# A change to a kernel

A Trainium2 kernel in raw Bass. Each change is traced through the code before it is run; then its result is given, and at the end why.

## The inputs

The reference program's inputs, by name, type and shape:

~~~text
x: float32 [4, 2048, 512]
ctx_1024: float32 [4, 77, 512]
g_xattn: float32 [1]
g_ffn: float32 [1]
L0_ffn_W: float32 [512, 512]
L0_ffn_b: float32 [512]
L0_ffn_lora_down: float32 [4, 100]
L0_ffn_lora_up: float32 [50, 4]
L0_ffn_down_aux: float32 [100, 512]
L0_ffn_up_aux: float32 [512, 50]
~~~

## The kernel

This version passes the check below. Parts that the changes do not touch are left out, as marked.

~~~python
from contextlib import ExitStack
import concourse.bass as bass
from concourse import mybir
F32 = mybir.dt.float32
F32R = mybir.dt.float32r
ALU = mybir.AluOpType
ACT = mybir.ActivationFunctionType
AX = mybir.AxisListType
P = 128
EPS = 1e-5
XRING = 8
UNIT = 2
ORING = 4
TRING = 4
YRING = 3
def build_kernel(nc, x, xt_in, ctx_in, W, b, low_in, low_out, out):
    B, S, D = x.shape
    V = ctx_in.shape[1]
    LR = low_in.shape[1] - D
    U = low_out.shape[0]
    LQ = 32
    KC = D // P
    TB = S // P
    T = B * TB
    HB = XRING
    STATS, ROWS, CENTRE, TURN, PRODUCT, TAKE, SWITCH = HB, HB + 1, HB + 2, HB + 3, HB + 4, HB + 5, 2 * HB - 1
    H = D // 2
    VP = V + 1
    Q = P // 2
    R = VP - Q
    K0 = 96 + R
    DMAS = 5
    FIRST = DMAS + 1
    TAIL = 48
    PACK = (VP, V + TAIL, 2 * V - TAIL)
    BY = 16
    assert TB == 2 * HB and VP + R <= 96 and D == 512 and B == 4 and TAIL % BY == 0 and V <= PACK[2] <= PACK[1] <= P
    x_units = x.rearrange("b (u p n) d -> (b u) p n d", p=P, n=UNIT)
    out_units = out.rearrange("b (u p n) d -> (b u) p n d", p=P, n=UNIT)
    with ExitStack() as stack:
        def sb(name, shape, dt=F32):
            return stack.enter_context(nc.sbuf_tensor(name, shape, dt))
        def ps(name, shape, dt=F32):
            return stack.enter_context(nc.psum_tensor(name, shape, dt))
        def sem(name):
            return stack.enter_context(nc.semaphore(name))
        ident = sb("ident", [P, P])
        b_row = sb("b_row", [P, D])
        tg = sb("tg", [P, 2])
        tg_row = sb("tg_row", [P, 1])
        half_neg = sb("half_neg", [P, 2])
        eps = sb("eps", [P, 2])
        bias_g = sb("bias_g", [P, D])
        low_in_sb = sb("low_in_sb", [low_in.shape[0], LR + D])
        low_out_sb = sb("low_out_sb", [U, LR + D])
        up_st = sb("up_st", [LR, D], F32R)
        dn_st = sb("dn_st", [LR, D], F32R)
        w_all = sb("w_all", [P, 2 + KC * D])
        w_part = w_all[:, 2:2 + KC * D].rearrange("p (c o i) -> p c o i", c=KC, o=KC)
        wc = sb("wc", [P, KC, 2, D + VP], F32R)
        c_rows = sb("c_rows", [P, D])
        c_bn = sb("c_bn", [P, 6])
        c_mv = sb("c_mv", [P, 2])
        c_cent = sb("c_cent", [P, D])
        ct = sb("ct", [P, 2, 2, KC, P], F32R)
        v_hi = sb("v_hi", [P, 2 * D], F32R)
        v_lo = sb("v_lo", [P, 2 * D], F32R)
        stacks = sb("stacks", [P, 2, 2, 2 * D], F32R)
        x_sb = sb("x_sb", [P, XRING, D])
        xt_raw = sb("xt_raw", [P, XRING // UNIT, UNIT, KC, P])
        xT = sb("xT", [P, TRING, 2, KC, P], F32R)
        bn = sb("bn", [P, 2, 6])
        stat = sb("stat", [P, 4, 3])
        stat_eps = sb("stat_eps", [P, 4, 2])
        rs = sb("rs", [P, 4, 2])
        s_max = sb("s_max", [P, 2])
        neg_max = sb("neg_max", [P, 2])
        expd = sb("expd", [P, 2, Q + V - 1])
        e_sum = sb("e_sum", [P, 2])
        e_inv = sb("e_inv", [P, 2])
        p_ext = sb("p_ext", [P, 2, 1 + 2 * V])
        pT = sb("pT", [P, 2, 2, P], F32R)
        x1 = sb("x1", [P, 2, D])
        x1_sum = sb("x1_sum", [P, 2])
        x1_nmean = sb("x1_nmean", [P, 2])
        squares = sb("squares", [P, 2, D])
        x1_bias = sb("x1_bias", [P, 4, D])
        o_sb = sb("o_sb", [P, ORING, D])
        y_ps = ps("y_ps", [P, YRING, 2, D])
        a_ps = ps("a_ps", [P, D])
        c_ps = ps("c_ps", [P, D])
        ct_all = c_ps[:, :].rearrange("p (c v) -> p c v", c=KC)
        def ct_ps(n):
            return ct_all[:, :, 0:PACK[n]]
        def ct_part(n, part):
            return ct[:, n % 2, part, :, 0:PACK[n]]
        def y_half(k, h):
            return y_ps[:, k % YRING, h, :]
        def y_both(k):
            return y_ps[:, k % YRING, :, 0:H]
        def scores(k):
            return y_half(k, 1)[:, H:H + V]
        def p_transposed(k):
            if k >= T - 2:
                return c_ps[:, (k - T + 2) * P:(k - T + 3) * P]
            return y_half(k, 0)[:, H:H + P]
        def twice(k):
            e = expd[:, k % 2, 0:1]
            return bass.AP(tensor=e.tensor, offset=e.offset, ap=[e.ap[0], [Q - 1, 2], [1, V]])
        def cw_ps(n):
            return a_ps[0:VP, :] if n == 0 else c_ps[0:PACK[n], :]
        def up_bank():
            return y_ps[0:LR, 0, 0, :]
        def w_bank(c):
            return y_ps[:, 1 + c // 2, c % 2, :]
        ld_x = [sem(f"ld_x{i}") for i in range(XRING // UNIT)]
        st_o = [sem(f"st_o{i}") for i in range(ORING // UNIT)]
        ld_w = [sem(f"ld_w{i}") for i in range(KC)]
        ld_b, ld_in, ld_out, ld_ctx = (sem(n) for n in ("ld_b", "ld_in", "ld_out", "ld_ctx"))
        zeroed, ident_ok, tg_ok, biasg_ok = (sem(n) for n in ("zeroed", "ident_ok", "tg_ok", "biasg_ok"))
# ... lines 121 to 125 left out
        c_cols, cw_mm, v_hi_ok, v_lo_ok = (sem(n) for n in ("c_cols", "cw_mm", "v_hi_ok", "v_lo_ok"))
        stacked = [sem(f"stacked{i}") for i in range(2)]
        ld_xt = [sem(f"ld_xt{i}") for i in range(XRING // UNIT)]
        xh_ready, xl_ready, x_done = (sem(n) for n in ("xh_ready", "xl_ready", "x_done"))
        bn_ok, mv_ready, rs_own, rs_ready = (sem(n) for n in ("bn_ok", "mv_ready", "rs_own", "rs_ready"))
        max_own, nmax_ready, exp_done, inv_ready, p_ready = (
            sem(n) for n in ("max_own", "nmax_ready", "exp_done", "inv_ready", "p_ready"))
        expd_ok, x0_hi, first_hi, first_lo = (sem(n) for n in ("expd_ok", "x0_hi", "first_hi", "first_lo"))
        s_ready, pt_ready, pT_hi, pT_lo, a_ready, y_ready = (
            sem(n) for n in ("s_ready", "pt_ready", "pT_hi", "pT_lo", "a_ready", "y_ready"))
        last_x1b_ready = sem("last_x1b_ready")
        x1_ready, nmean_ready, var1_ready, x1b_ready, out_ready = (
            sem(n) for n in ("x1_ready", "nmean_ready", "var1_ready", "x1b_ready", "out_ready"))
        def all_tiles(step, prep, until=T + 1):
            for t in range(until):
                step(t, t)
                if t % TB >= HB and t < T - 2 * TB:
                    prep(t // TB + 1, t % TB)
        def switches(t, k):
            return t % TB == k and t < T - TB
        def packs(t, k):
            return t % TB == k and t < T - 2 * TB
        def columns_done(n):
            return 2 * n + 2 + (2 if n >= 2 else 0)
        def real(t):
            return 0 <= t < T
        def first(t, n):
            return t < n
        def x_landed(eng, t, k):
            eng.wait_ge(ld_x[k % XRING // UNIT], 16 * (unit_turn(t, k, XRING) + 1))
        def xt_landed(eng, t, k):
            if t == 0:
                eng.wait_ge(ld_first_xt, 16)
            else:
                eng.wait_ge(ld_xt[k % XRING // UNIT], 16 * (unit_turn(t, k, XRING) + 1))
        def stack_landed(n):
            return 16 * (FIRST, DMAS + 2, FIRST + 3 + DMAS + 1, 2 * DMAS + 2)[n]
        def unit_turn(t, k, ring):
            return t // ring
# ... lines 165 to 169 left out
        def _(sp):
# ... lines 171 to 185 left out
            def stack_hi(n, at, cols):
                lead = 1 if n else 0
                copy(n, slice(lead, VP), 0, v_hi, at, cols)
                copy(n, slice(96, K0), 0, v_hi, at + Q - lead, cols)
                copy(n, slice(lead, Q), 1, v_hi, at, cols)
            def stack_lo(n, at, cols):
                lead = 1 if n else 0
                copy(n, slice(VP, VP + R), 0, v_lo, at + Q - lead, cols)
                copy(n, slice(Q + lead, P), 1, v_lo, at, cols)
# ... lines 195 to 222 left out
            def unit(u):
                o, i, later = u % (ORING // UNIT), u % (XRING // UNIT), u + XRING // UNIT
                sp.wait_ge(out_ready, UNIT * u + UNIT)
                sp.dma_start(out_units[u].rearrange("p n d -> p (n d)"),
                             o_sb[:, UNIT * o:UNIT * o + UNIT, :].rearrange("p n d -> p (n d)")).then_inc(st_o[o], 16)
                if later < T // UNIT:
                    load_x(later, i)
                    sp.wait_ge(xl_ready, UNIT * u + UNIT)
                    load_xt(later, i)
# ... lines 232 to 252 left out
            NU = TB // UNIT
            for u in range(B * NU - 1):
                n, k = u // NU, u % NU
                if n < 2 and k == 1:
                    sp.wait_ge(v_lo_ok, 2 * n + 2)
                    load_ctx(n + 1)
                if n == 0 and k == 0:
# ... lines 260 to 264 left out
                if n == 1 and k == 1:
                    sp.wait_ge(y_ready, TB)
                    stack_head(2)
                if n == 1 and k == NU - 2:
                    rows_cast(2)
                    stack_rest(2)
                if n == 2 and k == 1:
                    sp.wait_ge(y_ready, 2 * TB)
                    stack_hi(3, V - TAIL, slice(0, 2 * D))
                    stack_lo(3, V - TAIL, slice(0, 2 * D))
                unit(u)
            for n in range(UNIT):
                t = T - UNIT + n
                sp.wait_ge(out_ready, t + 1)
                sp.dma_start(out_units[T // UNIT - 1][:, n, :], o_sb[:, t % ORING, :]).then_inc(st_o[-1], 16)
            for i, s in enumerate(st_o):
                sp.wait_ge(s, 16 * (T // ORING) + (16 * (UNIT - 1) if i == len(st_o) - 1 else 0))
        @block.gpsimd
        def _(pool):
            pool.memset(ident[:, :], 0.0).then_inc(ident_ok, 1)
            pool.memset(half_neg[:, :], -0.5).then_inc(ident_ok, 1)
            pool.memset(eps[:, :], EPS).then_inc(ident_ok, 1)
            pool.wait_ge(ident_ok, 3)
            pool.affine_select(out=ident[:, :], in_=ident[:, :], compare_op=ALU.not_equal, fill=1.0,
                               base=0, pattern=[[-1, P]], channel_multiplier=1).then_inc(ident_ok, 1)
            pool.memset(c_rows[0:1, :], 0.0).then_inc(row0_ok, 1)
            pool.memset(stacks[:, :, 0, :].bitcast(F32), 0.0).then_inc(zeroed, 1)
            pool.memset(wc[:, :, :, D + V:D + VP].bitcast(F32), 0.0).then_inc(zeroed, 1)
            def x_lo(t, k):
                if t == 0:
                    pool.wait_ge(x0_hi, 1)
                else:
                    pool.wait_ge(xh_ready, t)
                pool.tensor_tensor(xT[:, k % TRING, 1, :, :], xt_raw[:, k % XRING // UNIT, k % UNIT, :, :],
                                   xT[:, k % TRING, 0, :, :].bitcast(F32), ALU.subtract).then_inc(xl_ready, 1)
            def step(t, k):
                if real(t - 1) and real(t):
                    j, q = (k - 1) % 2, (k - 1) % 4
                    if first(t - 1, 1):
                        pool.wait_ge(biasg_ok, 1)
                    pool.wait_ge(x1_ready, t)
                    if not first(t, 5):
                        pool.wait_ge(out_ready, t - 4)
                    pool.tensor_tensor(x1_bias[:, q, :], x1[:, j, :], bias_g[:, :], ALU.add).then_inc(x1b_ready, 1)
                if not real(t):
                    if real(t + 2):
                        x_lo(t + 2, k + 2)
                q, a, b = (k + 2) % 4, 0 if real(t + 2) else 1, 2 if real(t - 1) else 1
                if real(t - 1):
                    pool.wait_ge(var1_ready, t)
                if real(t + 2):
                    pool.wait_ge(mv_ready, t + 3)
                pool.tensor_tensor(stat_eps[:, q, a:b], stat[:, q, 1 + a:1 + b], eps[:, a:b], ALU.add).then_inc(rs_own, 1)
                pool.wait_ge(rs_own, t + 3)
                pool.tensor_tensor(rs[:, q, a:b], stat_eps[:, q, a:b], half_neg[:, a:b], ALU.pow).then_inc(rs_ready, 1)
                if real(t) and real(t + 2):
                    x_lo(t + 2, k + 2)
            def prep(n, k):
                pass
            xt_landed(pool, 0, 0)
            pool.tensor_copy(xT[:, 0, 0, :, :], xt_raw[:, 0, 0, :, :]).then_inc(x0_hi, 1)
            for k in (-2, -1):
                step(k, k)
            pool.wait_ge(ld_b, 16)
            pool.tensor_scalar(bias_g[:, :], b_row[:, 0:D], tg[:, 1:2], None, ALU.mult).then_inc(biasg_ok, 1)
            all_tiles(step, prep)
        @block.scalar
        def _(act):
            act.dma_start(c_rows[1:VP, :], ctx_in[0]).then_inc(ld_ctx, 16)
            act.dma_start(low_out_sb[:, :], low_out).then_inc(ld_out, 16)
            load_w(act, 1)
            act.dma_start(xt_raw[:, 0, 0, :, :].rearrange("p c r -> p (c r)"), xt_in[0, :, 0:D]).then_inc(ld_first_xt, 16)
            def ctx_rows_hi(n):
                act.wait_ge(ld_ctx, 32 * n + 16)
                if n == 0:
                    act.wait_ge(row0_ok, 1)
                    act.wait_ge(tg_ok, 1)
                else:
                    act.wait_ge(stacked[(n - 1) % 2], stack_landed(n - 1))
                if n == 2:
                    act.wait_ge(stacked[0], 16 * (FIRST + 3))
                act.activation(v_hi[0:PACK[n], 0:D], c_rows[0:PACK[n], :], ACT.Copy, scale=tg[0:PACK[n], 0:1]).then_inc(v_hi_ok, 1)
            def ctx_product_hi(n):
                act.wait_ge(cw_mm, n + 1)
                act.activation(v_hi[0:PACK[n], D:2 * D], cw_ps(n), ACT.Copy, scale=tg[0:PACK[n], 0:1]).then_inc(v_hi_ok, 1)
            def prep(n, k):
                if k == TURN:
                    act.wait_ge(c_tr, n + 1)
                    act.activation(ct_part(n, 0), ct_ps(n), ACT.Copy).then_inc(ct_hi_ok, 1)
            def ctx_columns(n):
                act.wait_ge(s_ready, TB * n)
                act.wait_ge(ct_lo_ok, min(n, 2) + 1)
                for part in range(2):
                    if n == 2:
                        act.activation(wc[:, :, part, D:D + TAIL], ct[:, 1, part, :, V:V + TAIL].bitcast(F32), ACT.Copy)\
                            .then_inc(c_cols, 1)
                        act.activation(wc[:, :, part, D + TAIL:D + V], ct[:, 0, part, :, 0:V - TAIL].bitcast(F32), ACT.Copy)\
                            .then_inc(c_cols, 1)
                    else:
                        at = 0 if n == 1 else V - TAIL
                        act.activation(wc[:, :, part, D:D + V], ct[:, n % 2 if n == 1 else 0, part, :, at:at + V].bitcast(F32),
                                       ACT.Copy).then_inc(c_cols, 1)
            def x_hi(t, k):
                xt_landed(act, t, k)
                if not first(t, TRING):
                    act.wait_ge(x_done, t - TRING + 1)
                act.activation(xT[:, k % TRING, 0, :, :], xt_raw[:, k % XRING // UNIT, k % UNIT, :, :], ACT.Copy)\
                    .then_inc(xh_ready, 1)
            def p_hi(t, k):
                act.wait_ge(pt_ready, t + 1)
                act.activation(pT[0:96, k % 2, 0, :], p_transposed(k)[0:96, :], ACT.Copy).then_inc(pT_hi, 1)
                act.activation(pT[Q:P, k % 2, 1, :], p_transposed(k)[0:Q, :], ACT.Copy).then_inc(pT_hi, 1)
            def exponents(t, k):
                j = k % 2
                act.wait_ge(nmax_ready, t + 1)
                if first(t, 1):
                    act.wait_ge(expd_ok, 1)
                act.activation(expd[:, j, 0:V], scores(k), ACT.Exp, bias=neg_max[:, j:j + 1],
                               scale=rs[:, k % 4, 0:1], accum_out=e_sum[:, j:j + 1]).then_inc(exp_done, 1)
            def probabilities(t, k):
                j = k % 2
                act.wait_ge(inv_ready, t + 1)
                act.activation(p_ext[:, j, 1:1 + 2 * V].rearrange("p (a v) -> p a v", a=2), twice(k), ACT.Copy,
                               scale=e_inv[:, j:j + 1]).then_inc(p_ready, 1)
            def variance(t, k):
                s = (k + 3) % 4
                act.wait_ge(nmean_ready, t + 1)
                act.activation(squares[:, k % 2, :], x1[:, k % 2, :], ACT.Square, bias=x1_nmean[:, k % 2:k % 2 + 1],
                               scale=D ** -0.5, accum_out=stat[:, s, 2:3]).then_inc(var1_ready, 1)
            def first_product_hi():
                act.wait_ge(cw_mm, 1)
                act.wait_ge(zeroed, 1)
                act.wait_ge(row_gate_ok, 1)
                act.activation(stacks[0:VP, 0, 0, D:2 * D], cw_ps(0), ACT.Copy, scale=tg_row[0:VP, 0:1]).then_inc(first_hi, 1)
            def first_product_copies():
                act.wait_ge(first_hi, 1)
                act.activation(stacks[0:Q, 0, 1, D:2 * D], stacks[0:Q, 0, 0, D:2 * D].bitcast(F32), ACT.Copy)\
                    .then_inc(first_hi, 1)
                act.activation(stacks[96:K0, 0, 0, D:2 * D], stacks[Q:VP, 0, 0, D:2 * D].bitcast(F32), ACT.Copy)\
                    .then_inc(first_hi, 1)
            def step(t, k):
                if real(t - 1):
                    p_hi(t - 1, k - 1)
                if t == T:
                    variance(t - 2, k - 2)
                if switches(t, SWITCH):
                    ctx_columns(t // TB + 1)
                if real(t):
                    exponents(t, k)
                if t == 0:
                    first_product_hi()
                if real(t):
                    probabilities(t, k)
                if t == 0:
                    first_product_copies()
                if real(t + 2):
                    x_hi(t + 2, k + 2)
                if real(t - 1) and t != T - 1:
                    variance(t - 1, k - 1)
                if packs(t, STATS):
                    ctx_rows_hi(t // TB + 1)
                if packs(t, TAKE):
                    ctx_product_hi(t // TB + 1)
            act.wait_ge(low_mm, 1)
            act.activation(dn_st[:, :], a_ps[0:LR, :], ACT.Copy).then_inc(dn_hi_ok, 1)
            act.wait_ge(low_mm, 2)
            act.activation(up_st[:, :], up_bank(), ACT.Copy).then_inc(up_hi_ok, 1)
            prep(0, TURN)
            act.wait_ge(ct_hi_ok, 1)
            act.activation(wc[:, :, 0, D:D + V], ct_part(0, 0)[:, :, 1:VP].bitcast(F32), ACT.Copy).then_inc(c_cols, 1)
            act.wait_ge(ld_w[0], 16)
            act.activation(tg[:, :], w_all[:, 0:2], ACT.Tanh).then_inc(tg_ok, 1)
            act.wait_ge(tg_ok, 1)
            act.activation(tg_row[:, :], tg[:, 0:1], ACT.Copy).then_inc(row_gate, 1)
            for c in range(KC):
                act.wait_ge(w_tr, c + 1)
                act.activation(wc[:, c, 0, 0:D], w_bank(c), ACT.Copy, scale=tg[:, 1:2]).then_inc(w_hi_ok, 1)
            ctx_rows_hi(0)
            x_hi(1, 1)
            all_tiles(step, prep)
        @block.tensor
        def _(pe):
            def stay_busy(count):
                for _ in range(count):
                    pe.matmul(y_ps[:, 0, 1, 0:P], ident[:, :], ident[:, :], start=True, stop=True)
# ... lines 450 to 452 left out
            pe.matmul(a_ps[0:LR, :], low_in_sb[:, 0:LR], low_in_sb[:, LR:LR + D], start=True, stop=True)\
                .then_inc(low_mm, 1)
            def prep(n, k):
                if k == TURN:
                    pe.wait_ge(c_centred, n + 1)
                    if n:
                        pe.wait_ge(v_lo_ok, 2 * n)
                    for c in range(KC):
                        mm = pe.transpose(ct_ps(n)[:, c, :], c_cent[0:PACK[n], c * P:(c + 1) * P], ident[0:PACK[n], 0:PACK[n]])
                    mm.then_inc(c_tr, 1)
                if k == PRODUCT:
                    pe.wait_ge(ct_hi_ok, n + 1)
                    pe.wait_ge(ct_lo_ok, n + 1)
                    m = 0
                    for c in range(KC):
                        for lhs, rhs in ((0, 0), (0, 1), (1, 0)):
                            mm = pe.matmul(cw_ps(n), ct_part(n, lhs)[:, c, :], wc[:, c, rhs, 0:D],
                                           start=(m == 0), stop=(m == 3 * KC - 1))
                            m += 1
                    mm.then_inc(cw_mm, 1)
            def x_product(t, k, h, chunks):
                n = H if h == 0 else H + VP
                for c in chunks:
                    for part, w in ((0, 0), (0, 1), (1, 0)):
                        mm = pe.matmul(y_half(k, h)[:, 0:n], xT[:, k % TRING, part, c, :], wc[:, c, w, h * H:h * H + n],
                                       start=(c == 0 and part == 0 and w == 0),
                                       stop=(c == KC - 1 and part == 1), skip_group_check=True)
                if chunks[-1] == KC - 1:
                    mm.then_inc(s_ready if h == 1 else x_done, 1)
            def cw_part(c, lhs, rhs):
                return pe.matmul(cw_ps(0), ct_part(0, lhs)[:, c, :], wc[:, c, rhs, 0:D], start=(c == 0 and lhs == 0 and rhs == 0),
                                 stop=(c == KC - 1 and rhs == 1), skip_group_check=True)
            def first_scores():
                pe.wait_ge(xl_ready, 1)
                pe.wait_ge(c_cols, 2)
                pe.wait_ge(ct_lo_ok, 1)
                for c in range(KC):
# ... lines 490 to 495 left out
                    mm = pe.matmul(y_half(0, 1)[:, 0:H + VP], xT[:, 0, 0, c, :], wc[:, c, 1, H:H + H + VP],
                                   start=False, stop=(c == KC - 1), skip_group_check=True)
                mm.then_inc(s_ready, 1)
                for c in range(KC):
                    mm = cw_part(c, 0, 1)
                mm.then_inc(cw_mm, 1)
            def p_transpose(t, k):
                pe.wait_ge(p_ready, 2 * t + 2)
                pe.matmul(p_transposed(k)[0:96, :], p_ext[:, k % 2, 0:96], ident[:, :],
                          is_transpose=True, start=(t >= T - 2), stop=True, skip_group_check=True).then_inc(pt_ready, 1)
            def p_product(t, k):
                pe.wait_ge(pT_hi, 2 * t + 2)
                pe.wait_ge(pT_lo, 2 * t + 2)
                pair = t // TB % 2
                if k % TB == 0:
                    pe.wait_ge(stacked[pair], stack_landed(t // TB))
                    if t == 0:
                        pe.wait_ge(first_hi, 3)
                        pe.wait_ge(first_lo, 1)
                if not first(t, 1):
                    pe.wait_ge(x1_ready, t)
                rows = (K0, P)
                for s in range(2):
                    mm = pe.matmul(a_ps[:, :], pT[0:rows[s], k % 2, s, :], stacks[0:rows[s], pair, s, 0:D],
                                   start=(s == 0), stop=(s == 1))
                mm.then_inc(a_ready, 1)
                for h in (1, 0):
                    for s in range(2):
                        mm = pe.matmul(y_half(k, h)[:, 0:H], pT[0:rows[s], k % 2, s, :],
                                       stacks[0:rows[s], pair, s, D + h * H:D + (h + 1) * H],
                                       start=False, stop=(s == 1), skip_group_check=True)
                mm.then_inc(y_ready, 1)
            def step(t, k):
                if t == 0:
                    first_scores()
                elif real(t):
                    pe.wait_ge(xl_ready, t + 1)
                    if not first(t, YRING):
                        pe.wait_ge(out_ready, t - YRING + 1)
                    if k % TB == 0:
                        pe.wait_ge(c_cols, columns_done(t // TB))
                    x_product(t, k, 1, range(0, 1))
                if real(t - 1):
                    p_transpose(t - 1, k - 1)
                if real(t):
                    if t:
                        x_product(t, k, 1, range(1, KC))
                    x_product(t, k, 0, range(0, KC // 2))
                if real(t - 1):
                    p_product(t - 1, k - 1)
                if real(t) and t != T - 2:
                    x_product(t, k, 0, range(KC // 2, KC))
            def last_two():
                a, b = T - 2, T - 1
                pe.wait_ge(xl_ready, b + 1)
                pe.wait_ge(out_ready, b - YRING + 1)
                x_product(b, b, 1, range(0, KC // 2))
                p_transpose(a, a)
                x_product(b, b, 1, range(KC // 2, KC))
                x_product(a, a, 0, range(KC // 2, KC))
                p_product(a, a)
                x_product(b, b, 0, range(0, 1))
                p_transpose(b, b)
                x_product(b, b, 0, range(1, KC))
                p_product(b, b)
            def w_transposes(c):
                pe.wait_ge(ld_w[c], 16)
                for o in range(KC):
                    pe.matmul(w_bank(c)[:, o * P:(o + 1) * P], w_part[:, c, o, :], ident[:, :],
                              is_transpose=True, start=(o == 0), stop=False, skip_group_check=True)
            def low_rank(c):
                pe.matmul(w_bank(c), dn_st[:, c * P:(c + 1) * P], up_st[:, :], start=False, stop=True,
                          skip_group_check=True).then_inc(w_tr, 1)
            pe.wait_ge(ld_out, 16)
            pe.matmul(up_bank(), low_out_sb[:, 0:LR], low_out_sb[:, LR:LR + D], start=True, stop=True)\
# ... lines 571 to 576 left out
            for c in range(1, KC):
                w_transposes(c)
                low_rank(c)
            all_tiles(step, prep, T - 1)
            last_two()
        @block.vector
        def _(dve):
            dve.memset(expd[:, :, :], 0.0).then_inc(expd_ok, 1)
            def ctx_rows_lo(n):
                dve.wait_ge(c_own, 2 * n + 1)
                dve.wait_ge(v_hi_ok, 2 * n if n else 1)
                m = PACK[n]
                dve.scalar_tensor_tensor(out=v_lo[0:m, 0:D], in0=c_rows[0:m, :], scalar=tg[0:m, 0:1],
                                         in1=v_hi[0:m, 0:D].bitcast(F32), op0=ALU.mult, op1=ALU.subtract)\
                    .then_inc(v_lo_ok, 1)
            def ctx_mean(n):
                dve.bn_aggr(c_mv[0:PACK[n], :], c_bn[0:PACK[n], :]).then_inc(c_own, 1)
            def prep(n, k):
                if k == STATS:
                    dve.wait_ge(ld_ctx, 32 * n + 16)
                    if n == 0:
                        dve.wait_ge(row0_ok, 1)
                    dve.bn_stats(c_bn[0:PACK[n], :], c_rows[0:PACK[n], :]).then_inc(c_own, 1)
                if k == ROWS:
                    ctx_rows_lo(n)
                    ctx_mean(n)
                if k == CENTRE:
                    dve.wait_ge(c_own, 2 * n + 2)
                    if n == 0:
                        dve.wait_ge(ident_ok, 4)
                        dve.tensor_scalar(c_cent[0:VP, :], c_rows[0:VP, :], c_mv[0:VP, 0:1], ident[0:VP, 0:1],
                                          ALU.subtract, ALU.add).then_inc(c_centred, 1)
                    else:
                        dve.tensor_scalar(c_cent[0:PACK[n], :], c_rows[0:PACK[n], :], c_mv[0:PACK[n], 0:1], None, ALU.subtract)\
                            .then_inc(c_centred, 1)
                if k == TURN:
                    dve.wait_ge(ct_hi_ok, n + 1)
                    dve.tensor_tensor(ct_part(n, 1), ct_ps(n), ct_part(n, 0).bitcast(F32), ALU.subtract)\
                        .then_inc(ct_lo_ok, 1)
                if k == TAKE:
                    dve.wait_ge(v_hi_ok, 2 * n + 1)
                    m = PACK[n]
                    dve.scalar_tensor_tensor(out=v_lo[0:m, D:2 * D], in0=cw_ps(n), scalar=tg[0:m, 0:1],
                                             in1=v_hi[0:m, D:2 * D].bitcast(F32), op0=ALU.mult, op1=ALU.subtract)\
                        .then_inc(v_lo_ok, 1)
            def row_stats(t, k):
                x_landed(dve, t, k)
                dve.bn_stats(bn[:, k % 2, :], x_sb[:, k % XRING, :]).then_inc(bn_ok, 1)
                dve.wait_ge(bn_ok, t + 1)
                dve.bn_aggr(stat[:, k % 4, 0:2], bn[:, k % 2, :]).then_inc(mv_ready, 1)
            def maxima(t, k):
                j = k % 2
                dve.wait_ge(s_ready, t + 1)
                dve.reduce_max(s_max[:, j:j + 1], scores(k), AX.X).then_inc(max_own, 1)
                dve.wait_ge(max_own, t + 1)
                dve.wait_ge(rs_ready, t + 1)
                dve.tensor_scalar(neg_max[:, j:j + 1], s_max[:, j:j + 1], rs[:, k % 4, 0:1], -1.0,
                                  ALU.mult, ALU.mult).then_inc(nmax_ready, 1)
                if not first(t, 2):
                    dve.wait_ge(pt_ready, t - 1)
                dve.tensor_scalar(p_ext[:, j, 0:1], stat[:, k % 4, 0:1], -1.0, None, ALU.mult).then_inc(p_ready, 1)
            def x1_rows(t, k):
                j = k % 2
                dve.wait_ge(a_ready, t + 1)
                if not first(t, 2):
                    dve.wait_ge(var1_ready, t - 1)
                    dve.wait_ge(x1b_ready, t - 1)
                dve.scalar_tensor_tensor(out=x1[:, j, :], in0=a_ps[:, :], scalar=1.0, in1=x_sb[:, k % XRING, :],
                                         op0=ALU.mult, op1=ALU.add, accum_out=x1_sum[:, j:j + 1])\
                    .then_inc(x1_ready, 1)
            def x1_mean(t, k):
                j = k % 2
                dve.wait_ge(x1_ready, t + 1)
                dve.tensor_scalar(x1_nmean[:, j:j + 1], x1_sum[:, j:j + 1], -D ** -1.5, None, ALU.mult)\
                    .then_inc(nmean_ready, 1)
            def inverse(t, k):
                j = k % 2
                dve.wait_ge(exp_done, t + 1)
                dve.reciprocal(e_inv[:, j:j + 1], e_sum[:, j:j + 1]).then_inc(inv_ready, 1)
            def p_lo(t, k):
                j, r = k % 2, p_transposed(k)
                dve.wait_ge(pT_hi, 2 * t + 1)
                dve.tensor_tensor(pT[96:K0, j, 0, :], r[Q:VP, :], pT[Q:VP, j, 0, :].bitcast(F32), ALU.subtract)\
                    .then_inc(pT_lo, 1)
                dve.wait_ge(pT_hi, 2 * t + 2)
                dve.tensor_tensor(pT[0:Q, j, 1, :], r[0:Q, :], pT[0:Q, j, 0, :].bitcast(F32), ALU.subtract)\
                    .then_inc(pT_lo, 1)
            def output(t, k):
                q = k % 4
                dve.wait_ge(y_ready, t + 1)
                dve.wait_ge(rs_ready, t + 4)
                if t == T - 1:
                    dve.wait_ge(last_x1b_ready, 1)
                else:
                    dve.wait_ge(x1b_ready, t + 1)
                if not first(t, ORING):
                    dve.wait_ge(st_o[q // UNIT], 16 * unit_turn(t, k, ORING))
                dve.scalar_tensor_tensor(out=o_sb[:, q, :].rearrange("p (h d) -> p h d", h=2), in0=y_both(k),
                                         scalar=rs[:, (k + 3) % 4, 1:2],
                                         in1=x1_bias[:, q, :].rearrange("p (h d) -> p h d", h=2),
                                         op0=ALU.mult, op1=ALU.add).then_inc(out_ready, 1)
            def first_product_lo():
                dve.wait_ge(first_hi, 1)
                dve.scalar_tensor_tensor(out=v_lo[Q:VP, D:2 * D], in0=cw_ps(0)[Q:VP, :], scalar=tg_row[Q:VP, 0:1],
                                         in1=stacks[Q:VP, 0, 0, D:2 * D].bitcast(F32), op0=ALU.mult, op1=ALU.subtract)\
                    .then_inc(v_lo_ok, 1)
                dve.scalar_tensor_tensor(out=stacks[Q:P, 0, 1, D:2 * D], in0=cw_ps(0)[0:Q, :], scalar=tg_row[0:Q, 0:1],
                                         in1=stacks[0:Q, 0, 0, D:2 * D].bitcast(F32), op0=ALU.mult, op1=ALU.subtract)\
                    .then_inc(first_lo, 1)
            def step(t, k):
                if real(t):
                    maxima(t, k)
                if t == 0:
                    row_stats(1, 1)
                if real(t - 2) and t < T - 1:
                    output(t - 2, k - 2)
                if real(t):
                    inverse(t, k)
                if t == 0:
                    first_product_lo()
                if real(t - 1):
                    x1_rows(t - 1, k - 1)
                    x1_mean(t - 1, k - 1)
                if real(t + 2):
                    row_stats(t + 2, k + 2)
                if not real(t):
                    dve.tensor_tensor(x1_bias[:, (k - 1) % 4, :], x1[:, (k - 1) % 2, :], bias_g[:, :], ALU.add)\
                        .then_inc(last_x1b_ready, 1)
                if real(t):
                    p_lo(t, k)
                if t >= T - 1:
                    output(t - 2, k - 2)
                if t == T:
                    output(t - 1, k - 1)
            prep(0, STATS)
            dve.wait_ge(c_own, 1)
            ctx_mean(0)
# ... lines 714 to 730 left out
                if c == 2:
                    row_stats(0, 0)
            ctx_rows_lo(0)
            all_tiles(step, prep)
def kernel(x, ctx_1024, g_xattn, g_ffn, L0_ffn_W, L0_ffn_b, L0_ffn_lora_down, L0_ffn_lora_up,
           L0_ffn_down_aux, L0_ffn_up_aux):
    import numpy as np
# ... lines 738 to 749 left out
    rows = np.reshape(L0_ffn_W, (d // 128, 128, d // 128, 128))
    rows = np.reshape(np.transpose(rows, (1, 2, 0, 3)), (128, d * d // 128))
# ... lines 752 to 758 left out
    for name, a in ins.items():
        arrays[f"in_{name}"] = np.ascontiguousarray(a)
        args.append(nc.dram_tensor(f"in_{name}", arrays[f"in_{name}"].shape, mybir.dt.from_np(arrays[f"in_{name}"].dtype),
                                   kind="ExternalInput").ap())
    out = nc.dram_tensor("out", x.shape, F32, kind="ExternalOutput").ap()
# ... lines 764 to 767 left out
~~~

## The check

Each version is built for the chip and then run in the instruction-level simulator with its race detector on. The run must end, and the outputs must be finite and agree with the reference within bounds. A version can fail by a data race, a semaphore race, a deadlock, NaN or inf, wrong values, a read of memory that it has not written, or a refusal by the build. The simulator fills memory that was never written with NaN and refuses most reads of bytes that still belong to an earlier tile.

## Change 1, to the kernel above

~~~diff
--- before.py
+++ after.py
@@ -45,47 +45,47 @@
         def sem(name):
             return stack.enter_context(nc.semaphore(name))
         ident = sb("ident", [P, P])
+        wc = sb("wc", [P, KC, 2, D + VP], F32R)
+        xT = sb("xT", [P, TRING, 2, KC, P], F32R)
+        low_in_sb = sb("low_in_sb", [low_in.shape[0], LR + D])
+        low_out_sb = sb("low_out_sb", [U, LR + D])
+        v_hi = sb("v_hi", [P, 2 * D], F32R)
+        v_lo = sb("v_lo", [P, 2 * D], F32R)
+        stacks = sb("stacks", [P, 2, 2, 2 * D], F32R)
+        ct = sb("ct", [P, 2, 2, KC, P], F32R)
+        w_all = sb("w_all", [P, 2 + KC * D])
+        up_st = sb("up_st", [LR, D], F32R)
+        dn_st = sb("dn_st", [LR, D], F32R)
+        c_rows = sb("c_rows", [P, D])
+        c_cent = sb("c_cent", [P, D])
         b_row = sb("b_row", [P, D])
+        pT = sb("pT", [P, 2, 2, P], F32R)
+        p_ext = sb("p_ext", [P, 2, 1 + 2 * V])
         tg = sb("tg", [P, 2])
         tg_row = sb("tg_row", [P, 1])
         half_neg = sb("half_neg", [P, 2])
         eps = sb("eps", [P, 2])
-        bias_g = sb("bias_g", [P, D])
-        low_in_sb = sb("low_in_sb", [low_in.shape[0], LR + D])
-        low_out_sb = sb("low_out_sb", [U, LR + D])
-        up_st = sb("up_st", [LR, D], F32R)
-        dn_st = sb("dn_st", [LR, D], F32R)
-        w_all = sb("w_all", [P, 2 + KC * D])
-        w_part = w_all[:, 2:2 + KC * D].rearrange("p (c o i) -> p c o i", c=KC, o=KC)
-        wc = sb("wc", [P, KC, 2, D + VP], F32R)
-        c_rows = sb("c_rows", [P, D])
         c_bn = sb("c_bn", [P, 6])
         c_mv = sb("c_mv", [P, 2])
-        c_cent = sb("c_cent", [P, D])
-        ct = sb("ct", [P, 2, 2, KC, P], F32R)
-        v_hi = sb("v_hi", [P, 2 * D], F32R)
-        v_lo = sb("v_lo", [P, 2 * D], F32R)
-        stacks = sb("stacks", [P, 2, 2, 2 * D], F32R)
-        x_sb = sb("x_sb", [P, XRING, D])
-        xt_raw = sb("xt_raw", [P, XRING // UNIT, UNIT, KC, P])
-        xT = sb("xT", [P, TRING, 2, KC, P], F32R)
         bn = sb("bn", [P, 2, 6])
         stat = sb("stat", [P, 4, 3])
         stat_eps = sb("stat_eps", [P, 4, 2])
         rs = sb("rs", [P, 4, 2])
         s_max = sb("s_max", [P, 2])
         neg_max = sb("neg_max", [P, 2])
-        expd = sb("expd", [P, 2, Q + V - 1])
         e_sum = sb("e_sum", [P, 2])
         e_inv = sb("e_inv", [P, 2])
-        p_ext = sb("p_ext", [P, 2, 1 + 2 * V])
-        pT = sb("pT", [P, 2, 2, P], F32R)
-        x1 = sb("x1", [P, 2, D])
         x1_sum = sb("x1_sum", [P, 2])
         x1_nmean = sb("x1_nmean", [P, 2])
-        squares = sb("squares", [P, 2, D])
+        expd = sb("expd", [P, 2, Q + V - 1])
+        bias_g = sb("bias_g", [P, D])
+        x1 = sb("x1", [P, 2, D])
         x1_bias = sb("x1_bias", [P, 4, D])
         o_sb = sb("o_sb", [P, ORING, D])
+        squares = sb("squares", [P, 2, D])
+        x_sb = sb("x_sb", [P, XRING, D])
+        xt_raw = sb("xt_raw", [P, XRING // UNIT, UNIT, KC, P])
+        w_part = w_all[:, 2:2 + KC * D].rearrange("p (c o i) -> p c o i", c=KC, o=KC)
         y_ps = ps("y_ps", [P, YRING, 2, D])
         a_ps = ps("a_ps", [P, D])
         c_ps = ps("c_ps", [P, D])
@@ -95,14 +95,22 @@
         def ct_part(n, part):
             return ct[:, n % 2, part, :, 0:PACK[n]]
         def y_half(k, h):
+            if k == T - 1 and h == 1:
+                return c_ps[:, :]
             return y_ps[:, k % YRING, h, :]
+        def spare():
+            return y_ps[:, (T - 1) % YRING, 1, :]
+        def a_bank(k):
+            return spare() if k == T - 1 else a_ps[:, :]
         def y_both(k):
             return y_ps[:, k % YRING, :, 0:H]
         def scores(k):
             return y_half(k, 1)[:, H:H + V]
         def p_transposed(k):
-            if k >= T - 2:
-                return c_ps[:, (k - T + 2) * P:(k - T + 3) * P]
+            if k == T - 1:
+                return c_ps[:, H + VP:H + VP + P]
+            if k == T - 2:
+                return spare()[:, 0:P]
             return y_half(k, 0)[:, H:H + P]
         def twice(k):
             e = expd[:, k % 2, 0:1]
@@ -133,7 +141,7 @@
         expd_ok, x0_hi, first_hi, first_lo = (sem(n) for n in ("expd_ok", "x0_hi", "first_hi", "first_lo"))
         s_ready, pt_ready, pT_hi, pT_lo, a_ready, y_ready = (
             sem(n) for n in ("s_ready", "pt_ready", "pT_hi", "pT_lo", "a_ready", "y_ready"))
-        last_x1b_ready = sem("last_x1b_ready")
+        last_x1b_ready, last_mean = (sem(n) for n in ("last_x1b_ready", "last_mean"))
         x1_ready, nmean_ready, var1_ready, x1b_ready, out_ready = (
             sem(n) for n in ("x1_ready", "nmean_ready", "var1_ready", "x1b_ready", "out_ready"))
         def all_tiles(step, prep, until=T + 1):
@@ -273,12 +281,14 @@
                     stack_hi(3, V - TAIL, slice(0, 2 * D))
                     stack_lo(3, V - TAIL, slice(0, 2 * D))
                 unit(u)
-            for n in range(UNIT):
-                t = T - UNIT + n
-                sp.wait_ge(out_ready, t + 1)
-                sp.dma_start(out_units[T // UNIT - 1][:, n, :], o_sb[:, t % ORING, :]).then_inc(st_o[-1], 16)
+            sp.wait_ge(out_ready, T - 1)
+            sp.dma_start(out_units[T // UNIT - 1][:, 0, :], o_sb[:, (T - 2) % ORING, :]).then_inc(st_o[-1], 16)
+            for h in range(2):
+                sp.wait_ge(out_ready, T + h)
+                sp.dma_start(out_units[T // UNIT - 1][:, 1, h * H:(h + 1) * H],
+                             o_sb[:, (T - 1) % ORING, h * H:(h + 1) * H]).then_inc(st_o[-1], 16)
             for i, s in enumerate(st_o):
-                sp.wait_ge(s, 16 * (T // ORING) + (16 * (UNIT - 1) if i == len(st_o) - 1 else 0))
+                sp.wait_ge(s, 16 * (T // ORING) + (32 if i == len(st_o) - 1 else 0))
         @block.gpsimd
         def _(pool):
             pool.memset(ident[:, :], 0.0).then_inc(ident_ok, 1)
@@ -298,6 +308,8 @@
                 pool.tensor_tensor(xT[:, k % TRING, 1, :, :], xt_raw[:, k % XRING // UNIT, k % UNIT, :, :],
                                    xT[:, k % TRING, 0, :, :].bitcast(F32), ALU.subtract).then_inc(xl_ready, 1)
             def step(t, k):
+                if t == T - 3:
+                    x_lo(t + 2, k + 2)
                 if real(t - 1) and real(t):
                     j, q = (k - 1) % 2, (k - 1) % 4
                     if first(t - 1, 1):
@@ -317,7 +329,7 @@
                 pool.tensor_tensor(stat_eps[:, q, a:b], stat[:, q, 1 + a:1 + b], eps[:, a:b], ALU.add).then_inc(rs_own, 1)
                 pool.wait_ge(rs_own, t + 3)
                 pool.tensor_tensor(rs[:, q, a:b], stat_eps[:, q, a:b], half_neg[:, a:b], ALU.pow).then_inc(rs_ready, 1)
-                if real(t) and real(t + 2):
+                if real(t) and t < T - 3:
                     x_lo(t + 2, k + 2)
             def prep(n, k):
                 pass
@@ -405,26 +417,35 @@
             def step(t, k):
                 if real(t - 1):
                     p_hi(t - 1, k - 1)
-                if t == T:
-                    variance(t - 2, k - 2)
+                if t == T - 3:
+                    x_hi(t + 2, k + 2)
                 if switches(t, SWITCH):
                     ctx_columns(t // TB + 1)
-                if real(t):
-                    exponents(t, k)
+                exponents(t, k)
                 if t == 0:
                     first_product_hi()
-                if real(t):
-                    probabilities(t, k)
+                probabilities(t, k)
                 if t == 0:
                     first_product_copies()
-                if real(t + 2):
+                if t < T - 3:
                     x_hi(t + 2, k + 2)
-                if real(t - 1) and t != T - 1:
+                if real(t - 1):
                     variance(t - 1, k - 1)
                 if packs(t, STATS):
                     ctx_rows_hi(t // TB + 1)
                 if packs(t, TAKE):
                     ctx_product_hi(t // TB + 1)
+            def last_tiles():
+                p_hi(T - 3, T - 3)
+                exponents(T - 2, T - 2)
+                probabilities(T - 2, T - 2)
+                exponents(T - 1, T - 1)
+                p_hi(T - 2, T - 2)
+                probabilities(T - 1, T - 1)
+                variance(T - 3, T - 3)
+                p_hi(T - 1, T - 1)
+                variance(T - 2, T - 2)
+                variance(T - 1, T - 1)
             act.wait_ge(low_mm, 1)
             act.activation(dn_st[:, :], a_ps[0:LR, :], ACT.Copy).then_inc(dn_hi_ok, 1)
             act.wait_ge(low_mm, 2)
@@ -441,7 +462,8 @@
                 act.activation(wc[:, c, 0, 0:D], w_bank(c), ACT.Copy, scale=tg[:, 1:2]).then_inc(w_hi_ok, 1)
             ctx_rows_hi(0)
             x_hi(1, 1)
-            all_tiles(step, prep)
+            all_tiles(step, prep, T - 2)
+            last_tiles()
         @block.tensor
         def _(pe):
             def stay_busy(count):
@@ -500,10 +522,12 @@
                     mm = cw_part(c, 0, 1)
                 mm.then_inc(cw_mm, 1)
             def p_transpose(t, k):
-                pe.wait_ge(p_ready, 2 * t + 2)
+                if t == T - 1:
+                    pe.wait_ge(last_mean, 1)
+                pe.wait_ge(p_ready, min(2 * t + 2, 2 * T - 1))
                 pe.matmul(p_transposed(k)[0:96, :], p_ext[:, k % 2, 0:96], ident[:, :],
-                          is_transpose=True, start=(t >= T - 2), stop=True, skip_group_check=True).then_inc(pt_ready, 1)
-            def p_product(t, k):
+                          is_transpose=True, start=(t == T - 2), stop=True, skip_group_check=True).then_inc(pt_ready, 1)
+            def p_rows(t, k):
                 pe.wait_ge(pT_hi, 2 * t + 2)
                 pe.wait_ge(pT_lo, 2 * t + 2)
                 pair = t // TB % 2
@@ -512,13 +536,16 @@
                     if t == 0:
                         pe.wait_ge(first_hi, 3)
                         pe.wait_ge(first_lo, 1)
-                if not first(t, 1):
+                if not first(t, 1) and t < T - 1:
                     pe.wait_ge(x1_ready, t)
                 rows = (K0, P)
                 for s in range(2):
-                    mm = pe.matmul(a_ps[:, :], pT[0:rows[s], k % 2, s, :], stacks[0:rows[s], pair, s, 0:D],
+                    mm = pe.matmul(a_bank(k), pT[0:rows[s], k % 2, s, :], stacks[0:rows[s], pair, s, 0:D],
                                    start=(s == 0), stop=(s == 1))
                 mm.then_inc(a_ready, 1)
+            def p_products(t, k):
+                pair = t // TB % 2
+                rows = (K0, P)
                 for h in (1, 0):
                     for s in range(2):
                         mm = pe.matmul(y_half(k, h)[:, 0:H], pT[0:rows[s], k % 2, s, :],
@@ -528,7 +555,7 @@
             def step(t, k):
                 if t == 0:
                     first_scores()
-                elif real(t):
+                else:
                     pe.wait_ge(xl_ready, t + 1)
                     if not first(t, YRING):
                         pe.wait_ge(out_ready, t - YRING + 1)
@@ -537,27 +564,37 @@
                     x_product(t, k, 1, range(0, 1))
                 if real(t - 1):
                     p_transpose(t - 1, k - 1)
-                if real(t):
-                    if t:
-                        x_product(t, k, 1, range(1, KC))
-                    x_product(t, k, 0, range(0, KC // 2))
+                if t:
+                    x_product(t, k, 1, range(1, KC))
+                x_product(t, k, 0, range(0, KC // 2))
                 if real(t - 1):
-                    p_product(t - 1, k - 1)
-                if real(t) and t != T - 2:
-                    x_product(t, k, 0, range(KC // 2, KC))
-            def last_two():
-                a, b = T - 2, T - 1
+                    p_rows(t - 1, k - 1)
+                    p_products(t - 1, k - 1)
+                x_product(t, k, 0, range(KC // 2, KC))
+            def last_three():
+                z, a, b = T - 3, T - 2, T - 1
+                pe.wait_ge(xl_ready, a + 1)
+                pe.wait_ge(out_ready, a - YRING + 1)
+                x_product(a, a, 1, range(0, 1))
+                p_transpose(z, z)
+                x_product(a, a, 1, range(1, KC))
                 pe.wait_ge(xl_ready, b + 1)
+                pe.wait_ge(v_hi_ok, 5)
+                pe.wait_ge(v_lo_ok, 6)
+                x_product(b, b, 1, range(0, KC))
+                p_rows(z, z)
                 pe.wait_ge(out_ready, b - YRING + 1)
-                x_product(b, b, 1, range(0, KC // 2))
                 p_transpose(a, a)
-                x_product(b, b, 1, range(KC // 2, KC))
-                x_product(a, a, 0, range(KC // 2, KC))
-                p_product(a, a)
+                p_products(z, z)
+                x_product(a, a, 0, range(0, KC - 1))
+                p_rows(a, a)
+                p_transpose(b, b)
+                x_product(a, a, 0, range(KC - 1, KC))
+                p_products(a, a)
                 x_product(b, b, 0, range(0, 1))
-                p_transpose(b, b)
+                p_rows(b, b)
                 x_product(b, b, 0, range(1, KC))
-                p_product(b, b)
+                p_products(b, b)
             def w_transposes(c):
                 pe.wait_ge(ld_w[c], 16)
                 for o in range(KC):
@@ -577,8 +614,8 @@
             for c in range(1, KC):
                 w_transposes(c)
                 low_rank(c)
-            all_tiles(step, prep, T - 1)
-            last_two()
+            all_tiles(step, prep, T - 2)
+            last_three()
         @block.vector
         def _(dve):
             dve.memset(expd[:, :, :], 0.0).then_inc(expd_ok, 1)
@@ -634,14 +671,15 @@
                                   ALU.mult, ALU.mult).then_inc(nmax_ready, 1)
                 if not first(t, 2):
                     dve.wait_ge(pt_ready, t - 1)
-                dve.tensor_scalar(p_ext[:, j, 0:1], stat[:, k % 4, 0:1], -1.0, None, ALU.mult).then_inc(p_ready, 1)
+                dve.tensor_scalar(p_ext[:, j, 0:1], stat[:, k % 4, 0:1], -1.0, None, ALU.mult)\
+                    .then_inc(last_mean if t == T - 1 else p_ready, 1)
             def x1_rows(t, k):
                 j = k % 2
                 dve.wait_ge(a_ready, t + 1)
                 if not first(t, 2):
                     dve.wait_ge(var1_ready, t - 1)
                     dve.wait_ge(x1b_ready, t - 1)
-                dve.scalar_tensor_tensor(out=x1[:, j, :], in0=a_ps[:, :], scalar=1.0, in1=x_sb[:, k % XRING, :],
+                dve.scalar_tensor_tensor(out=x1[:, j, :], in0=a_bank(k), scalar=1.0, in1=x_sb[:, k % XRING, :],
                                          op0=ALU.mult, op1=ALU.add, accum_out=x1_sum[:, j:j + 1])\
                     .then_inc(x1_ready, 1)
             def x1_mean(t, k):
@@ -671,10 +709,16 @@
                     dve.wait_ge(x1b_ready, t + 1)
                 if not first(t, ORING):
                     dve.wait_ge(st_o[q // UNIT], 16 * unit_turn(t, k, ORING))
-                dve.scalar_tensor_tensor(out=o_sb[:, q, :].rearrange("p (h d) -> p h d", h=2), in0=y_both(k),
-                                         scalar=rs[:, (k + 3) % 4, 1:2],
-                                         in1=x1_bias[:, q, :].rearrange("p (h d) -> p h d", h=2),
-                                         op0=ALU.mult, op1=ALU.add).then_inc(out_ready, 1)
+                if t == T - 1:
+                    for h in range(2):
+                        cols = slice(h * H, (h + 1) * H)
+                        dve.scalar_tensor_tensor(out=o_sb[:, q, cols], in0=y_half(k, h)[:, 0:H], scalar=rs[:, (k + 3) % 4, 1:2],
+                                                 in1=x1_bias[:, q, cols], op0=ALU.mult, op1=ALU.add).then_inc(out_ready, 1)
+                else:
+                    dve.scalar_tensor_tensor(out=o_sb[:, q, :].rearrange("p (h d) -> p h d", h=2), in0=y_both(k),
+                                             scalar=rs[:, (k + 3) % 4, 1:2],
+                                             in1=x1_bias[:, q, :].rearrange("p (h d) -> p h d", h=2),
+                                             op0=ALU.mult, op1=ALU.add).then_inc(out_ready, 1)
             def first_product_lo():
                 dve.wait_ge(first_hi, 1)
                 dve.scalar_tensor_tensor(out=v_lo[Q:VP, D:2 * D], in0=cw_ps(0)[Q:VP, :], scalar=tg_row[Q:VP, 0:1],
@@ -684,30 +728,41 @@
                                          in1=stacks[0:Q, 0, 0, D:2 * D].bitcast(F32), op0=ALU.mult, op1=ALU.subtract)\
                     .then_inc(first_lo, 1)
             def step(t, k):
-                if real(t):
-                    maxima(t, k)
+                maxima(t, k)
                 if t == 0:
                     row_stats(1, 1)
-                if real(t - 2) and t < T - 1:
+                if real(t - 2):
                     output(t - 2, k - 2)
-                if real(t):
-                    inverse(t, k)
+                inverse(t, k)
                 if t == 0:
                     first_product_lo()
                 if real(t - 1):
                     x1_rows(t - 1, k - 1)
                     x1_mean(t - 1, k - 1)
-                if real(t + 2):
-                    row_stats(t + 2, k + 2)
-                if not real(t):
-                    dve.tensor_tensor(x1_bias[:, (k - 1) % 4, :], x1[:, (k - 1) % 2, :], bias_g[:, :], ALU.add)\
-                        .then_inc(last_x1b_ready, 1)
-                if real(t):
-                    p_lo(t, k)
-                if t >= T - 1:
-                    output(t - 2, k - 2)
-                if t == T:
-                    output(t - 1, k - 1)
+                row_stats(t + 2, k + 2)
+                p_lo(t, k)
+            def last_x1_bias():
+                dve.wait_ge(biasg_ok, 1)
+                dve.tensor_tensor(x1_bias[:, (T - 1) % 4, :], x1[:, (T - 1) % 2, :], bias_g[:, :], ALU.add).then_inc(last_x1b_ready, 1)
+            def last_tiles():
+                maxima(T - 2, T - 2)
+                output(T - 4, T - 4)
+                inverse(T - 2, T - 2)
+                maxima(T - 1, T - 1)
+                x1_rows(T - 3, T - 3)
+                inverse(T - 1, T - 1)
+                x1_mean(T - 3, T - 3)
+                p_lo(T - 2, T - 2)
+                x1_rows(T - 2, T - 2)
+                p_lo(T - 1, T - 1)
+                x1_mean(T - 2, T - 2)
+                output(T - 3, T - 3)
+                x1_rows(T - 1, T - 1)
+                x1_mean(T - 1, T - 1)
+                output(T - 2, T - 2)
+                dve.wait_ge(x1_ready, T)
+                last_x1_bias()
+                output(T - 1, T - 1)
             prep(0, STATS)
             dve.wait_ge(c_own, 1)
             ctx_mean(0)
@@ -731,7 +786,8 @@
                 if c == 2:
                     row_stats(0, 0)
             ctx_rows_lo(0)
-            all_tiles(step, prep)
+            all_tiles(step, prep, T - 2)
+            last_tiles()
 def kernel(x, ctx_1024, g_xattn, g_ffn, L0_ffn_W, L0_ffn_b, L0_ffn_lora_down, L0_ffn_lora_up,
            L0_ffn_down_aux, L0_ffn_up_aux):
     import numpy as np
~~~

### Trace

1. Hunks in order. (a) The SBUF allocations are reordered with the same names, shapes and dtypes; `w_part` moves below `w_all`. (b) `y_half(T-1,1)` becomes `c_ps`; `spare()` is `y_ps[:,0,1]`; `a_bank`; new `p_transposed` for the last two tiles. (c) New semaphore `last_mean`. (d) SP: the last tile's store splits in two; the final `st_o` count changes. (e) Pool: `x_lo(63)` moves to the head of step 61. (f) ACT: `x_hi(63)` moves forward; `last_tiles`. (g) PE: `p_product` splits into `p_rows` and `p_products`; `last_three` with new waits. (h) DVE: `last_mean`, `a_bank`, split `output(63)`, `last_x1_bias`, `last_tiles`.

2. Constants: B=4 and TB=16, so T=64. `VP + R <= 96` with R=VP-64 gives VP<=80; H=256. Tile 61 uses y slot 1, tile 62 slot 2, tile 63 slot 0. SBUF totals do not grow, and every tensor keeps its writers by name; `w_part` follows `w_all`. Each size is a multiple of 4 bytes, so fp32 operands stay aligned.

3. Does `c_ps` have room for tile 63? Scores sit in 256:256+V, and the transpose occupies H+VP up to at most 256+80+128=464, below 512. All of it lies in one bank.

4. Is `c_ps` free when `x_product(b, b, 1, range(0, KC))` starts? `prep` runs only for t<32, so n reaches 2. `v_hi_ok` counts 1, then 2 each for n=1 and 2, giving 5; `v_lo_ok` gives 2+2+2=6. The waits `pe.wait_ge(v_hi_ok, 5)` and `pe.wait_ge(v_lo_ok, 6)` therefore cover both readers of `cw_ps(2)`; the `ct_ps(2)` readers precede that product.

5. Accumulate bits in `c_ps`: the first `x_product` matmul has start=True over 128 partitions, which clears the bank. Columns from H+VP stay clear, so the tile 63 transpose with `start=(t == T - 2)` False overwrites there and leaves the bits of columns 0:H set. The Trainium skill's PSUM page states both: clearing covers the whole bank in the written quadrants, and a clear bit means overwrite. `p_products(63)` then adds to 0:H.

6. Is `spare` free for `p_transpose(62)`? Its last owner is tile 60 (60%3=0). `pe.wait_ge(out_ready, b - YRING + 1)` is 61, meaning output(60) finished. That transpose starts with True. Later `p_rows(63)` overwrites it with start at s==0, after `pT_hi` 128 and `pT_lo` 128, which include both reads of tile 62's transpose. Dropping the `x1_ready` wait at t=63 is sound because this bank is not `a_ps`. `p_rows(62)` does write `a_ps` and still waits `x1_ready` 62, tile 61's read.

7. Can `p_ready` be met by the wrong increments? `maxima(63)` now runs before `p_lo(62)`, so its increment could have replaced `probabilities(62)` at the count of 126. It goes to `last_mean` instead. At 126: 63 from DVE and 63 from ACT. `probabilities(63)` cannot come early, since it follows `p_hi(62)`, which needs transpose 62. At t=63, `min(128, 127)` is 63+64, plus `last_mean`. For t=61, `maxima(62)` follows `p_lo(61)`, which already needs transpose 61.

8. `p_ext` slot 1 for tile 63: `maxima(63)` waits `pt_ready` 62, transpose 61 done. `probabilities(63)` waits `inv_ready` 64, behind that on DVE. `expd` slot 1: nmax(63) comes after `p_lo(61)`, so transpose 61 and hence `probabilities(61)` are complete. The same chain covers `e_inv`; `e_sum` and `neg_max` were consumed by step 61 of DVE and ACT.

9. `pT` slots: `p_hi(62)` waits transpose 62, issued after `p_products(60)`; `p_hi(63)` waits transpose 63, issued after `p_products(61)`. Matmuls complete in program order by the TensorE page of the Trainium skill. `p_products(62)` uses slot 0, which nothing rewrites.

10. Bank conflicts: transpose 63 writes `c_ps` while scores(63) might be read. `last_mean` follows the reduce, and `p_ready` 127 follows the Exp. `p_products(61)` writes slot 1 after `p_rows(61)` waited both `pT` counts at 124. `p_products(62)` writes bank (2,1) after Exp(62). `p_products(63)` writes `c_ps` after `p_rows(63)`. No pair is left overlapping.

11. Early `x_hi(63)`: it waits `x_done` 60 (tile 59, same `xT` slot 3). Pool `x_lo(63)` waits `xh_ready` 63. Does Pool step 61 stall anyone by this? ACT reaches `x_hi(63)` after `p_hi(60)`, which needs PE step 61's transpose: `xl_ready` 62 from Pool step 59 and `out_ready` 59. Output(58) needs `rs_ready` 62, also step 59. No cycle. The guard `t < T - 3` stops a second `x_lo(63)`.

12. Tail walked for deadlock. PE: transpose 61 needs xl 63 (Pool step 60) and out 60 (DVE step 61); `x_product(63,1)` needs xl 64. DVE: maxima 62, output 60 (`rs_ready` 64 from Pool step 61, which needs var1 61 from ACT step 61 and mv 64 from DVE step 61), inverse 62, maxima 63, x1_rows 61, inverse 63 (Exp 63 precedes `p_hi(62)` on ACT), x1_mean 61, p_lo 62, x1_rows 62, p_lo 63. ACT meanwhile reaches `variance(61)` with nmean 62 done, then `p_hi(63)`. Output(61) needs `rs_ready` 65, so var1 62: done. `x1_rows(63)` needs a_ready 64; PE reaches it without a DVE result beyond `p_lo(63)`. Output(62) needs var1 63: variance 62 after `p_hi(63)`. Output(63) needs `rs_ready` 67, from Pool step 64 with var1 64. Everything advances.

13. Buffer reuse in that tail: `x1_rows(63)` waits var1 62 and x1b 62, so tile 61's row and `squares[1]` are finished. `last_x1_bias` follows `x1_ready` 64 and writes slot 3, last read by output(59) on DVE. Pool step 64 writes `rs[2,1]`; output(63) reads `rs[:, 66 % 4, 1:2]`, the same slot, and variance 63 wrote `stat[2]`. Nothing stale is read.

14. Stores: tile 63 increments `out_ready` twice, to 65; SP waits 63, 64, 65. `st_o[1]` holds 15 earlier units (240) plus three DMAs, 288; the final wait is 256+32=288. DVE already met 240 at output(62), so 240 at output(63) is no new ambiguity. The two halves are disjoint columns.

15. Operands: output(63) takes one PSUM tensor and SBUF others per instruction, and `x1_rows` on `spare` likewise; both are legal for VectorE. `row_stats` is called up to 63 only.

16. The left-out parts (first loads, stack copies) are not touched by the diff. The riskiest new access is the tile 63 transpose into `c_ps` beside live scores, closed by `last_mean` with `p_ready` 127; next is the `spare` reuse, closed by `out_ready` 61. No fault was found, so a pass is forecast.

Verdict before the run: it passes the check (chance of passing: 88 in 100).

### Result

The version passed the check. It also gave the right result on a Trainium2 chip.

## Why change 1 passed

A near version failed with a semaphore race:

~~~text
SemaphoreRace: PE (I-4187) waits for semaphore $156 p_ready >= 126, which can be met by Activation (I-1736) (incremented it to 126) and also by DVE (I-6031) (incremented it to 127): on hardware the wait may pass after either.
~~~

From that version to this one:

~~~diff
--- before.py
+++ after.py
@@ -142,5 +142,5 @@
         s_ready, pt_ready, pT_hi, pT_lo, a_ready, y_ready = (
             sem(n) for n in ("s_ready", "pt_ready", "pT_hi", "pT_lo", "a_ready", "y_ready"))
-        last_x1b_ready = sem("last_x1b_ready")
+        last_x1b_ready, last_mean = (sem(n) for n in ("last_x1b_ready", "last_mean"))
         x1_ready, nmean_ready, var1_ready, x1b_ready, out_ready = (
             sem(n) for n in ("x1_ready", "nmean_ready", "var1_ready", "x1b_ready", "out_ready"))
@@ -523,5 +523,7 @@
                 mm.then_inc(cw_mm, 1)
             def p_transpose(t, k):
-                pe.wait_ge(p_ready, 2 * t + 2)
+                if t == T - 1:
+                    pe.wait_ge(last_mean, 1)
+                pe.wait_ge(p_ready, min(2 * t + 2, 2 * T - 1))
                 pe.matmul(p_transposed(k)[0:96, :], p_ext[:, k % 2, 0:96], ident[:, :],
                           is_transpose=True, start=(t == T - 2), stop=True, skip_group_check=True).then_inc(pt_ready, 1)
@@ -670,5 +672,6 @@
                 if not first(t, 2):
                     dve.wait_ge(pt_ready, t - 1)
-                dve.tensor_scalar(p_ext[:, j, 0:1], stat[:, k % 4, 0:1], -1.0, None, ALU.mult).then_inc(p_ready, 1)
+                dve.tensor_scalar(p_ext[:, j, 0:1], stat[:, k % 4, 0:1], -1.0, None, ALU.mult)\
+                    .then_inc(last_mean if t == T - 1 else p_ready, 1)
             def x1_rows(t, k):
                 j = k % 2
~~~

The place most easily broken is the count on `p_ready`. DVE adds one in `maxima` and ACT adds one in `probabilities`. The wait for tile t is `2 * t + 2`, so tile 62 needs 126, meant as 63 from each engine.

In `last_tiles`, DVE now runs `maxima(T - 1, T - 1)` before `p_lo(T - 2, T - 2)`. Nothing holds it behind `probabilities(T - 2, T - 2)`. If it also incremented `p_ready`, 64 from DVE and 62 from ACT would make 126 with tile 62's probabilities unwritten.

The near version's message shows this: PE waits for `p_ready >= 126`, which ACT (I-1736) can meet and DVE (I-6031, to 127) also can. I-6031 is likely the mean write of `maxima(63)`. The message fits the rule that no wait may be met by an increment ordered neither after the wait nor after the increments that it counts.

`.then_inc(last_mean if t == T - 1 else p_ready, 1)` caps DVE's share at 63, so 126 needs ACT's 63rd. ACT's 64th cannot come early, because `probabilities(63)` follows `p_hi(62)`, which needs transpose 62. Tile 63 waits `last_mean` for its mean and `min(2 * t + 2, 2 * T - 1)`, 127 = 63 + 64, for its probabilities. The near version on a chip: not run.

The trace in hindsight. Step 7 decided it: it named the early `maxima(63)` increment, the count of 126 and the diversion to `last_mean`, which is the pair in the near version's message. Recounted and holding: `v_hi_ok` 5 and `v_lo_ok` 6 in step 4, `out_ready` 61 in step 6, the waits of the tail in step 12, and `st_o` 288 in step 14. The run settles the deadlock walk of step 12 and the bank reuse of steps 4 to 6 and 10 for the simulator; the chip run shows a right result there. Step 16 sets the left-out lines aside as untouched by the diff.

To carry over. When a software pipeline's tail moves one engine's step earlier, recount every semaphore that two engines increment, and check that no early increment can stand in for the one that a wait means.
